# A change to a kernel

A Trainium2 kernel in raw Bass. Each change is traced through the code before it is run; then its result is given, and at the end why.

## The inputs

From the reference program:

~~~python
kernel_name = 'mk_xattn_ffn_d2_seqx_r8_3e7f0e'
~~~

The reference program's inputs, by name, type and shape:

~~~text
x: float32 [16, 128, 256]
ctx_2048: float32 [16, 128, 256]
L0_xattn_ssm_kernel: float32 [16, 256]
L0_xattn_D: float32 [16]
L0_ffn_gate_weight: float32 [16, 256]
L0_ffn_e_score_correction_bias: float32 [16]
L0_ffn_gate_w: float32 [16, 128, 256]
L0_ffn_up_w: float32 [16, 128, 256]
L0_ffn_down_w: float32 [16, 256, 128]
L0_ffn_sh_gate_w: float32 [256, 256]
L0_ffn_sh_up_w: float32 [256, 256]
L0_ffn_sh_down_w: float32 [256, 256]
L1_ffn_Wg: float32 [8, 256]
L1_ffn_W1: float32 [896, 256]
L1_ffn_W2: float32 [256, 896]
L1_ffn_W3: float32 [896, 256]
L1_ffn_A1: float32 [8, 32, 256]
L1_ffn_B1: float32 [8, 896, 32]
L1_ffn_A2: float32 [8, 32, 896]
L1_ffn_B2: float32 [8, 256, 32]
L1_ffn_A3: float32 [8, 32, 256]
L1_ffn_B3: float32 [8, 896, 32]
~~~

## The kernel

This version passes the check below. Parts that the changes do not touch are left out, as marked.

~~~python
import concourse.bass as bass
from concourse import mybir
from contextlib import ExitStack
FP32 = mybir.dt.float32
F32R = mybir.dt.float32r
BF16 = mybir.dt.bfloat16
FP16 = mybir.dt.float16
INT32 = mybir.dt.int32
ALU = mybir.AluOpType
ACT = mybir.ActivationFunctionType
AX = mybir.AxisListType
P = 128
BATCH = 16
SEQ = 128
DIM = 256
TOKENS = BATCH * SEQ
TILES = TOKENS // P
HALVES = DIM // P
EPS = 1e-5
HEADS = 16
# ... lines 21 to 27 stand in the diff
GROUP_T = 512
TOKEN_GROUPS = TOKENS // GROUP_T
EXPERTS = 16
GROUPS = 4
TOP_GROUPS = 2
TOP_EXPERTS = 4
ROUTED_SCALE = 2.5
SHARED_BLOCKS = 2
FBLOCKS = EXPERTS + SHARED_BLOCKS
MOE_COLS = 3 * DIM
SHARED_STEPS = TOKEN_GROUPS * SHARED_BLOCKS
# ... lines 39 to 46 stand in the diff
ROUTED_TILES = 2 * ROUTED_PAIRS
ROW = DIM + EXPERTS
ROW_SLOTS, Y_SLOTS = 8, 4
# ... lines 50 to 56 stand in the diff
CTX_SLOTS = 3
LORA_EXPERTS = 8
RANK = 32
# ... lines 60 to 63 left out
def build(nc, a, out):
    x_rows = a["x"].rearrange("(t p) d -> p t d", p=P)
    out_rows = out.rearrange("(t p) d -> p t d", p=P)
    kpad_dram = nc.dram_tensor("kpad_scratch", [HEADS, KPAD], FP32).ap()
# ... lines 68 to 74 stand in the diff
            def keep(name, shape, dt=FP32):
                return residual.enter_context(nc.sbuf_tensor(name, shape, dt))
            ident = keep("ident", [P, P])
            norm = (keep("stats", [P, TILES, 6]), keep("meanvar", [P, TILES, 2]), keep("rstd", [P, TILES]),
                    keep("minus_half", [P, TILES]))
            x_sb = keep("x_sb", [P, TILES, DIM])
            bias_sb, comb_idx = keep("bias_sb", [P, EXPERTS]), keep("comb_idx", [P, TILES, TOP_EXPERTS], INT32)
# ... lines 82 to 93 stand in the diff
            w = [keep(n, [P, LORA_CHUNKS, LORA_COLS], F32R) for n in ("lora_w_hi", "lora_w_lo")]
            with ExitStack() as memory:
                tail_phase(nc, memory, a, stage, slots_dram, out_rows, ident, x_sb, comb_idx, norm, *w, ctx_ring, banks)
CONV_STEPS = HEADS * CHUNKS
END_PAIRS = CHUNK_B * SEQ // (2 * P)
BACK_AT, TURN_AT, LOGITS_AT = ({first + 3 * e: e for e in range(END_PAIRS) if first + 3 * e < CONV_STEPS}
                               for first in (18, 22, 24))
# ... lines 101 to 124 stand in the diff
        def sem(name):
            return s.enter_context(nc.semaphore(name))
        kpad_zero, k_loaded, d_added, kpad_stored = map(sem, ("kpad_zero", "k_loaded", "d_added", "kpad_stored"))
        toeplitz_loaded = [sem(f"toeplitz_loaded{i}") for i in range(len(TOEPLITZ_PARTS))]
        x_loaded = [sem(f"x_loaded{i}") for i in range(QUARTERS)]
# ... lines 130 to 138 stand in the diff
        y_ready, turned, xt_copied, hi_done, lo_done, logits_done = map(sem, (
# ... lines 140 to 149 stand in the diff
        def _(sp):
# ... lines 151 to 159 stand in the diff
                    [1, P], [KPAD, end - first], [1, 2 * P]])).then_inc(toeplitz_loaded[part], 16)
            def load_stage(k):
                sp.dma_start(stage[:, k % STAGES, :], a["moe_weights"][W_ORDER[k]]).then_inc(staged[k % STAGES], 16)
            load_x(0)
            load_x(1)
            load_context(0)
            sp.wait_ge(kpad_stored, 16)
            load_toeplitz(0)
# ... lines 168 to 188 stand in the diff
        def _(pool):
            def find_rstd(tiles, step, n):
                nc.gpsimd.tensor_scalar_add(rstd[:, tiles], meanvar[:, tiles, 1], EPS).then_inc(step, 1)
# ... lines 192 to 196 left out
                nc.gpsimd.tensor_tensor(shift[:, tiles], shift[:, tiles], rstd[:, tiles], ALU.mult).then_inc(step, 1)
            def query_rstd(i):
                pool.wait_ge(q_mv, i + 1)
                find_rstd(slice(4 * i, 4 * i + 4), q_rstd, 3 * i)
            def end_rstd(e):
# ... lines 202 to 215 stand in the diff
            nc.gpsimd.memset(minus_half[:, :], -0.5)
            pool.wait_ge(ident_done, 1)
            nc.gpsimd.affine_select(out=ident[:, :], in_=ident[:, :], compare_op=ALU.not_equal, fill=1.0,
                                    base=0, pattern=[[-1, P]], channel_multiplier=1).then_inc(ident_done, 1)
            query_rstd(0)
            query_rstd(1)
            for n, (h, c) in enumerate(CONV_ORDER):
                if n in QUERY_RSTD_AT:
# ... lines 224 to 243 stand in the diff
                end_rstd(e)
        @block.scalar
        def _(act):
            def normalize(tiles, pair, done):
                for k, t in enumerate(tiles):
                    last = nc.scalar.activation(y[:, pair % Y_PAIRS, k, :], x_sb[:, t, :], ACT.Identity,
                                                bias=shift[:, t:t + 1], scale=rstd[:, t:t + 1])
                last.then_inc(done, 1)
# ... lines 252 to 265 stand in the diff
                    act.wait_ge(turned, e - Y_PAIRS + 1)
                    act.wait_ge(y_stored[e % Y_PAIRS], 16 * (e // Y_PAIRS))
# ... lines 268 to 304 stand in the diff
                if e + 1 < PAIRS_T:
                    end_rows(e + 1)
                x_columns(e)
# ... lines 308 to 314 stand in the diff
                    for k in range(2):
                        last = nc.tensor.transpose(q_banks[p % 4][:, (2 * c + k) * P:(2 * c + k + 1) * P],
# ... lines 317 to 347 stand in the diff
                if e >= 1:
                    pe.wait_ge(xt_copied, e)
                else:
                    pe.wait_ge(q_copied, PAIRS_T)
# ... lines 352 to 356 left out
            def logits(e):
                if e == 0:
                    pe.wait_ge(gate_loaded, 32)
                pe.wait_ge(xt_copied, e + 1)
                for k in range(2):
# ... lines 362 to 368 stand in the diff
            for p in range(FIRST_HALF):
                turn_queries(p)
            for n in range(CONV_STEPS):
# ... lines 372 to 379 left out
                conv(n)
            logits(FIRST_HALF - 1)
# ... lines 382 to 388 stand in the diff
            for e in range(FIRST_HALF + 1, PAIRS_T):
                turn_rows(e)
                logits(e - 1)
            logits(PAIRS_T - 1)
        @block.vector
        def _(dve):
            def query_stats(i):
                dve.wait_ge(x_loaded[i], 16)
                for t in range(4 * i, 4 * i + 4):
                    nc.vector.bn_stats(stats[:, t, :], x_sb[:, t, :]).then_inc(q_stats, 1)
# ... lines 399 to 402 left out
            def query_rows(p):
                dve.wait_ge(q_rstd, 3 * (p // 2) + 2)
                if p >= Y_PAIRS:
                    dve.wait_ge(q_transposed, p - Y_PAIRS + 1)
                for k in range(2):
                    t = 2 * p + k
                    last = nc.vector.tensor_scalar(y[:, p % Y_PAIRS, k, :], x_sb[:, t, :], meanvar[:, t, 0:1],
                                                   rstd[:, t:t + 1], ALU.subtract, ALU.mult)
                last.then_inc(q_ready, 1)
            def add_attention(e):
                tiles = slice(2 * e, 2 * e + 2)
                dve.wait_ge(att_turned, e + 1)
                nc.vector.tensor_tensor(x_sb[:, tiles, :], x_sb[:, tiles, :],
                                        back_bank(e)[:, :].rearrange("p (t d) -> p t d", t=2),
                                        ALU.add).then_inc(x_added, 1)
            def end_stats(e):
                dve.wait_ge(x_added, e + 1)
                for t in (2 * e, 2 * e + 1):
                    last = nc.vector.bn_stats(stats[:, t, :], x_sb[:, t, :])
                last.then_inc(stats_done, 1)
            def end_mean(e):
                dve.wait_ge(stats_done, e + 1)
# ... lines 425 to 440 stand in the diff
                if n in QUERY_STATS_AT:
                    query_stats(QUERY_STATS_AT[n])
                if n in BACK_AT:
                    add_attention(BACK_AT[n])
# ... lines 445 to 465 stand in the diff
                add_attention(e)
# ... lines 467 to 473 stand in the diff
    return ((a_hi, b_hi), (a_hi, b_lo), (a_lo, b_hi))
def shared_products(nc, banks, w_hi, w_lo, x_hi, x_lo, m, which):
    n, token = EXPERTS + m % SHARED_BLOCKS, m // SHARED_BLOCKS * GROUP_T
    for g in which:
# ... lines 478 to 484 stand in the diff
    return last
def pick_first_max(dve_step, nc, values, shape, order, scratch):
    top, hit, top_hit = scratch
    top_wide, top_hit_wide = top.unsqueeze(2).broadcast_to(shape), top_hit.unsqueeze(2).broadcast_to(shape)
    dve_step(nc.vector.reduce_max(top, values, axis=AX.X))
    dve_step(nc.vector.tensor_tensor(hit, values, top_wide, ALU.is_equal))
    dve_step(nc.vector.tensor_tensor(hit, hit, order, ALU.mult))
    dve_step(nc.vector.reduce_max(top_hit, hit, axis=AX.X))
# ... lines 493 to 502 left out
def moe_phase(nc, memory, a, y_dram, slots_dram, ident, x_sb, bias_sb, comb_idx, x_hi, x_lo, w_hi, w_lo, ctx_ring,
              banks):
    def sb(name, shape, dt=FP32):
        return memory.enter_context(nc.sbuf_tensor(name, shape, dt))
    T, E, G, PER = TILES, EXPERTS, GROUPS, EXPERTS // GROUPS
    N_PICKS, h_cols = T * TOP_EXPERTS, 2 * P
    with nc.sbuf_tensor("lane_hot", [P, N_PICKS, P], FP16) as lane_hot:
# ... lines 510 to 513 left out
    with nc.sbuf_tensor("lora_stage_early", [P, STAGE_SLOTS, W_COLS], FP32) as lora_stage:
# ... lines 515 to 524 left out
    picked, slot = sb("picked", [P, T, E], BF16), sb("slot", [P, T, E])
# ... lines 526 to 532 left out
    tiles_of, tile_end, tile_start = (sb(n, [P, E]) for n in ("tiles_of", "tile_end", "tile_start"))
    tile_nums, tile_expert = sb("tile_nums", [P, ROUTED_TILES]), sb("tile_expert", [P, ROUTED_TILES])
# ... lines 535 to 543 stand in the diff
    gate_banks, up_banks, out_banks = banks[0:2], banks[2:4], banks[4:6]
    rank_bank, table_bank = banks[6], banks[7]
    turn_banks, gu_banks, y_banks, ht_bank = banks[0:2], banks[2:4], banks[4:6], banks[6]
    w_flat = [w[:, :, :].rearrange("p n c -> p (n c)") for w in (w_hi, w_lo)]
    with ExitStack() as s:
        def sem(name):
            return s.enter_context(nc.semaphore(name))
        order_done, sigmoid_done, step, picked_ready, weights_ready, weights_stored = map(sem, (
# ... lines 552 to 559 stand in the diff
        gathered = [sem(f"gathered{i}") for i in range(ROW_SLOTS // 2)]
        y_stored = [sem(f"y_stored{i}") for i in range(Y_SLOTS)]
        turned, xt_low, w_mul, w_found = map(sem, ("turned", "xt_low", "w_mul", "w_found"))
        h_turned, ht_high, ht_low, y_copied, ctx_loaded = map(sem, (
            "h_turned", "ht_high", "ht_low", "y_copied", "ctx_loaded"))
        lora_staged = sem("lora_staged_early")
        block = s.enter_context(nc.Block())
        def spread(v, block, width):
            return v[:, block * HOT_TILES:(block + 1) * HOT_TILES, 0:TOP_EXPERTS].unsqueeze(3).broadcast_to(
                [P, HOT_TILES, TOP_EXPERTS, width])
        def ids(v, width):
            return v[:, :].unsqueeze(1).unsqueeze(1).broadcast_to([P, HOT_TILES, TOP_EXPERTS, width])
# ... lines 572 to 588 stand in the diff
            for b in range(CTX_SLOTS):
                load_ctx(sp, a, ctx_ring, b, ctx_loaded)
            sp.wait_ge(table_done, HOT_BLOCKS)
            sp.wait_ge(offsets_ready, 1)
            for k in range(STAGE_SLOTS):
                sp.dma_start(lora_stage[:, k, :], lora_unit(a, k)).then_inc(lora_staged, 16)
            for q in range(ROUTED_PAIRS):
                sp.wait_ge(y_copied, q + 1)
# ... lines 597 to 599 left out
            for i in range(Y_SLOTS):
                sp.wait_ge(y_stored[i], 16 * (ROUTED_PAIRS // Y_SLOTS))
            sp.wait_ge(ctx_loaded, 32 * CTX_SLOTS)
            sp.wait_ge(lora_staged, 16 * STAGE_SLOTS)
        @block.tensor
        def _(pe):
# ... lines 606 to 609 left out
            def shared_down(m):
                n, first, last_one = EXPERTS + m % SHARED_BLOCKS, m % 2 == 0, m % 2 == 1
# ... lines 612 to 614 left out
                for t in range(GROUP_T // P):
                    rows = slice(t * P, (t + 1) * P)
# ... lines 617 to 660 left out
            def turn_rows(q):
# ... lines 662 to 664 left out
                else:
                    pe.wait_ge(prod_done, SHARED_STEPS)
                for c in range(HALVES):
                    for k in range(2):
                        last = nc.tensor.transpose(turn_banks[q % 2][:, (2 * c + k) * P:(2 * c + k + 1) * P],
# ... lines 670 to 677 stand in the diff
                for k in range(2):
                    for c in range(HALVES):
                        rows = slice((2 * c + k) * P, (2 * c + k + 1) * P)
                        w = [v[:, bass.ds(offset[q][k] + c * DIM, DIM)] for v in w_flat]
# ... lines 682 to 684 left out
                last.then_inc(gu_done, 1)
# ... lines 686 to 693 left out
            def down(q):
# ... lines 695 to 699 left out
                for k in range(2):
                    rows = slice(k * P, (k + 1) * P)
# ... lines 702 to 721 left out
        def _(act_eng):
            def silu_of(m):
                if m >= SHARED_EARLY:
                    act_eng.wait_ge(gu_done, m + 1 - SHARED_EARLY)
                nc.scalar.activation(silu[:, m % 2, :], gate_banks[m % 2][:, :], ACT.Silu).then_inc(silu_done, 1)
            def shared_high_part(m):
                act_eng.wait_ge(prod_done, m + 1)
                if m >= 2:
                    act_eng.wait_ge(down_done, m - 1)
                nc.scalar.copy(act_hi[:, m % 2, :], act[:, m % 2, :]).then_inc(hi_done, 1)
            nc.scalar.activation(scores[:, :, :], banks[7][:, 0:T * E].rearrange("p (t e) -> p t e", e=E),
                                 ACT.Sigmoid).then_inc(sigmoid_done, 1)
            silu_of(0)
            for m in range(SHARED_STEPS):
# ... lines 736 to 746 stand in the diff
                    act_eng.wait_ge(down_done, of_pairs(q - 1))
                nc.scalar.copy(ht_hi[:, q % 2, :], ht_bank[:, (q % 2) * DIM:(q % 2 + 1) * DIM]).then_inc(ht_high, 1)
            def rows_high(q):
                act_eng.wait_ge(turned, q + 1)
                if q >= 2:
                    act_eng.wait_ge(gu_done, of_pairs(q - 1) - SHARED_EARLY)
                else:
                    act_eng.wait_ge(down_done, SHARED_STEPS)
                nc.scalar.copy(xt_hi[:, q % 2, :], turn_banks[q % 2][:, :]).then_inc(hi_done, 1)
            def y_copy(q):
                act_eng.wait_ge(down_done, of_pairs(q + 1))
                if q >= Y_SLOTS:
                    act_eng.wait_ge(y_stored[q % Y_SLOTS], 16 * (q // Y_SLOTS))
                nc.scalar.copy(y_out[:, q % Y_SLOTS, :], y_banks[q % 2][:, :]).then_inc(y_copied, 1)
            def gate_silu(q):
                act_eng.wait_ge(gu_done, of_pairs(q + 1) - SHARED_EARLY)
                if q >= 2:
                    act_eng.wait_ge(prod_done, of_pairs(q - 1))
# ... lines 765 to 777 left out
        def _(pool):
# ... lines 779 to 797 left out
            for m in range(SHARED_STEPS):
                pool.wait_ge(hi_done, m + 1)
                if m >= 2:
# ... lines 801 to 813 stand in the diff
                    pool.wait_ge(w_mul, (i - ROW_SLOTS) // 2 + 1)
                nc.gpsimd.indirect_dma_start(
                    out=rows_in[:, i % ROW_SLOTS, :], out_offset=None, in_=y_dram[:, :],
                    in_offset=bass.IndirectOffsetOnAxis(ap=slot_token[:, i:i + 1], axis=0))\
                  .then_inc(gathered[i // 2 % (ROW_SLOTS // 2)], 16)
        @block.vector
        def _(dve):
# ... lines 821 to 886 left out
            def add_to_x(g):
                dve.wait_ge(down_done, SHARED_BLOCKS * (g + 1))
                for o in range(2):
                    rows = x_sb[:, 4 * g + 2 * o:4 * g + 2 * o + 2, :]
# ... lines 891 to 919 left out
            def lane_hots(block):
                nc.vector.tensor_tensor(hot_rows(lane_hot, block), ids(lanes, P), spread(lane_of, block, P),
                                        ALU.is_equal).then_inc(lane_hit, 1)
            def tile_hots(block):
                nc.vector.tensor_tensor(hot_rows(tile_hot, block), ids(tile_ids, ROUTED_TILES),
                                        spread(tile_of, block, ROUTED_TILES), ALU.is_equal).then_inc(tile_hit, 1)
                dve.wait_ge(tile_hit, block + 1)
                for u in range(block * HOT_TILES, (block + 1) * HOT_TILES):
                    rows = slice(u * TOP_EXPERTS, (u + 1) * TOP_EXPERTS)
                    nc.vector.tensor_scalar_mul(tile_hot[:, rows, :], tile_hot[:, rows, :], token_ids[:, u:u + 1])\
                      .then_inc(hot_ready, 1)
# ... lines 931 to 956 left out
            expert_weights()
            tile_ranges()
# ... lines 959 to 978 stand in the diff
                dve.wait_ge(ht_high, q + 1)
                if q >= 2:
                    dve.wait_ge(down_done, of_pairs(q - 1))
                nc.vector.tensor_tensor(ht_lo[:, q % 2, :], ht_bank[:, (q % 2) * DIM:(q % 2 + 1) * DIM],
                                        ht_hi[:, q % 2, :].bitcast(FP32), ALU.subtract).then_inc(ht_low, 1)
            def weight_products(q):
                dve.wait_ge(gathered[q % (ROW_SLOTS // 2)], 32 * (2 * q // ROW_SLOTS + 1))
                slot0 = 2 * q % ROW_SLOTS
                nc.vector.tensor_tensor(row_w[:, q % 2, :, :], rows_in[:, slot0:slot0 + 2, DIM:ROW],
                                        is_expert[:, 2 * q:2 * q + 2, :], ALU.mult).then_inc(w_mul, 1)
            def slot_weights(q):
                dve.wait_ge(w_mul, q + 1)
                nc.vector.reduce_sum(slot_w[:, q % 2, :], row_w[:, q % 2, :, :], axis=AX.X).then_inc(w_found, 1)
            def rows_low(q):
                dve.wait_ge(hi_done, of_pairs(q + 1))
                if q >= 2:
                    dve.wait_ge(gu_done, of_pairs(q - 1) - SHARED_EARLY)
                nc.vector.tensor_tensor(xt_lo[:, q % 2, :], turn_banks[q % 2][:, :],
                                        xt_hi[:, q % 2, :].bitcast(FP32), ALU.subtract).then_inc(xt_low, 1)
            def hidden(q):
# ... lines 999 to 1002 left out
                for k in range(2):
                    cols = slice(k * P, (k + 1) * P)
# ... lines 1005 to 1020 left out
def load_ctx(sp, a, ctx_ring, b, loaded):
    slot = b % CTX_SLOTS
# ... lines 1023 to 1027 left out
TG = 2
GT = TG * P
# ... lines 1030 to 1034 left out
ROW_TILES = 2
STAGE_SLOTS, W_COLS = 4, LORA_COLS // 2
# ... lines 1037 to 1045 left out
def tail_phase(nc, memory, a, stage, slots_dram, out_rows, ident, x_sb, comb_idx, norm, w_hi, w_lo, ctx_ring, banks):
    stats, meanvar, rstd, minus_half = norm
    def sb(name, shape, dt=FP32):
        return memory.enter_context(nc.sbuf_tensor(name, shape, dt))
    T, E = TILES, LORA_EXPERTS
# ... lines 1051 to 1057 left out
    x_t = sb("lora_x_t", [P, HALVES, GT])
    x_hi, x_lo = (sb(n, [P, 2, HALVES, GT], F32R) for n in ("lora_x_hi", "lora_x_lo"))
    gate_sb, order = sb("lora_gate", [P, HALVES, E]), sb("lora_order", [P, E])
# ... lines 1061 to 1073 left out
    with ExitStack() as s:
        def sem(name):
            return s.enter_context(nc.semaphore(name))
        ctx_loaded = [sem(f"ctx_loaded{i}") for i in range(CTX_SLOTS)]
        staged = [sem(f"lora_staged{i}") for i in range(STAGE_SLOTS)]
        gathered = [sem(f"gathered{t}") for t in range(ROW_TILES)]
        hi_split, lo_split, gate_loaded, order_done, ident_cast, stored = map(sem, (
# ... lines 1081 to 1084 left out
        att_done, x_added, stats_done, mv_done, rstd_step, z_ready, turned, xt_copied, x_hi_done, x_low = map(
            sem, ("att_done", "x_added", "stats_done", "mv_done", "rstd_step", "z_ready", "turned", "xt_copied",
                  "x_hi_done", "x_low"))
        logits_done, exp_ready, probs_exp, step, picks_ready, masks_spread, rw_spread, masks_copied, rw_copied = map(
            sem, ("logits_done", "exp_ready", "probs_exp", "step", "picks_ready", "masks_spread", "rw_spread",
                  "masks_copied", "rw_copied"))
        a_done, am_mul, am_hi_done, am_lo_dve, am_lo_pool = map(sem, (
            "a_done", "am_mul", "am_hi_done", "am_lo_dve", "am_lo_pool"))
        first_done, second_done, silu_done, prod_done, weighted, both_done, hi_done, lo_done, down_done = map(sem, (
# ... lines 1094 to 1503 left out
            def normalize(G):
                dve.wait_ge(att_rstd, 3 * (G + 1))
                if G >= 1:
                    dve.wait_ge(scores_done, TG * G)
                for k in range(TG):
                    b = TG * G + k
                    nc.vector.tensor_scalar(y[:, k, :], x_sb[:, b, :], meanvar[:, b, 0:1], rstd[:, b:b + 1],
                                            ALU.subtract, ALU.mult).then_inc(y_ready, 1)
# ... lines 1512 to 1738 left out
~~~

## The check

Each version is built for the chip and then run in the instruction-level simulator with its race detector on. The run must end, and the outputs must be finite and agree with the reference within bounds. A version can fail by a data race, a semaphore race, a deadlock, NaN or inf, wrong values, a read of memory that it has not written, or a refusal by the build. The simulator fills memory that was never written with NaN and refuses most reads of bytes that still belong to an earlier tile.

## Change 1, to the kernel above

~~~diff
--- before.py
+++ after.py
@@ -21,7 +21,6 @@
 HEAD_DIM = 8
 CHUNK_B = 8
 CHUNKS = BATCH // CHUNK_B
-PAIRS = CHUNK_B * HEAD_DIM * HEAD_DIM
 KPAD = 3 * P
 KV_SLOTS, CONV_SETS = 3, 2
 CONV_ORDER = [(h, c) for c in range(CHUNKS) for h in range(HEADS)]
@@ -39,8 +38,7 @@
 SHARED_EARLY = 1
 LAG = 2
 W_ORDER = [EXPERTS + n for n in range(SHARED_BLOCKS)] + list(range(EXPERTS))
-SPLIT_EARLY = HEADS // 2
-STAGES, LATE_STAGES = 4, 2
+STAGES = 2
 BIG = 1e30
 SENTINELS = 8 - TOP_EXPERTS
 ROUTED_PAIRS = (TOKENS * TOP_EXPERTS // P + EXPERTS) // 2
@@ -50,7 +48,7 @@
 RANK_STEP = 2
 HOT_TILES = 4
 HOT_BLOCKS = TILES // HOT_TILES
-LANE_ORDER = (0, 2, 1, 3)
+LANE_ORDER = (0, 1, 2, 3)
 LOAD_PAIRS = 10
 ROUNDING = 1.5 * 2 ** 23
 SOFTMAX_SCALE = DIM ** -0.5
@@ -68,7 +66,8 @@
     y_dram = nc.dram_tensor("y_scratch", [TOKENS, ROW], FP32).ap()
     slots_dram = nc.dram_tensor("slots_scratch", [ROUTED_TILES * P, DIM], FP32).ap()
     with ExitStack() as whole:
-        banks = [whole.enter_context(nc.psum_tensor(f"bank{i}", [P, 512], FP32)) for i in range(8)]
+        psum = whole.enter_context(nc.psum_tensor("psum", [P, 8, 512], FP32))
+        banks = [psum[:, i, :] for i in range(8)]
         def far(name, shape, dt=F32R):
             return whole.enter_context(nc.sbuf_tensor(name, shape, dt, side="right"))
         with ExitStack() as residual:
@@ -82,12 +81,9 @@
             with ExitStack() as layer:
                 def parts(name, shape):
                     return [layer.enter_context(nc.sbuf_tensor(name + part, shape, F32R)) for part in ("_hi", "_lo")]
-                with ExitStack() as place:
-                    place.enter_context(nc.sbuf_tensor("early_w_place", [P, SPLIT_EARLY - SHARED_BLOCKS, MOE_COLS], F32R))
-                    early_stage = place.enter_context(nc.sbuf_tensor("early_stage", [P, STAGES, MOE_COLS], FP32))
                 w = parts("moe_w", [P, FBLOCKS, MOE_COLS])
                 with ExitStack() as memory:
-                    x_parts = first_phase(nc, memory, a, x_rows, kpad_dram, y_dram, ident, x_sb, bias_sb, norm, early_stage, *w, banks)
+                    x_parts = first_phase(nc, memory, a, x_rows, kpad_dram, y_dram, ident, x_sb, bias_sb, norm, *w, psum, banks)
                 ctx_ring = far("ctx_ring", [P, CTX_SLOTS, 2 * DIM], FP32)
                 with ExitStack() as memory:
                     stage = moe_phase(nc, memory, a, y_dram, slots_dram, ident, x_sb, bias_sb, comb_idx, *x_parts, *w, ctx_ring, banks)
@@ -101,24 +97,35 @@
 RSTD_AT, LOW_AT = ({first + 3 * e: e for e in range(END_PAIRS) if first + 3 * e < CONV_STEPS} for first in (22, 25))
 QUERY_STATS_AT, QUERY_RSTD_AT = {2: 2, 4: 3}, {6: 2, 8: 3}
 QUERY_TURNS_AT = {7: (4, 5), 9: (6, 7)}
-def first_phase(nc, memory, a, x_rows, kpad_dram, y_dram, ident, x_sb, bias_sb, norm, stage, w_hi, w_lo, banks):
+HALF_HEAD = HEAD_DIM // 2
+OWN, KV_COLS = HALF_HEAD * HALF_HEAD, HALF_HEAD * (HALF_HEAD + HEAD_DIM)
+ALL_COLS = HEAD_DIM * HEAD_DIM
+CHUNK_T = CHUNK_B * SEQ
+LOWS_AT = {5 + 2 * k if k < 3 else 11 + 5 * (k - 3) // 4: k for k in range(FBLOCKS)}
+def distinct(n):
+    return n % 2 == 1
+def token_cols(v, first, count):
+    at = first % CHUNK_T
+    return v[:, first // CHUNK_T, :, at:at + count]
+def first_phase(nc, memory, a, x_rows, kpad_dram, y_dram, ident, x_sb, bias_sb, norm, w_hi, w_lo, psum, banks):
     stats, meanvar, rstd, minus_half = norm
-    PAIRS_T, QUARTERS, Y_PAIRS = TILES // 2, 4, 3
-    FIRST_HALF = PAIRS_T // CHUNKS
+    PAIRS_T, QUARTERS, Y_PAIRS, X_SLOTS = TILES // 2, 4, 3, 3
+    FIRST_HALF, DVE_ROWS = PAIRS_T // CHUNKS, 3
     with ExitStack() as own:
         def sb(name, shape, dt=FP32, **where):
             return own.enter_context(nc.sbuf_tensor(name, shape, dt, **where))
         toeplitz = sb("toeplitz", [P, HEADS, 2 * P], side="right")
-        ctx_t, q_t = sb("ctx_t", [P, HALVES, TOKENS]), sb("q_t", [P, HALVES, TOKENS])
+        ctx_t, q_t = (sb(name, [P, CHUNKS, HALVES, CHUNK_T]) for name in ("ctx_t", "q_t"))
         y = sb("y", [P, Y_PAIRS, 2, DIM])
-        kv = sb("kv", [P, KV_SLOTS, HALVES, PAIRS])
-        prod = sb("prod", [P, 2, PAIRS])
+        kv = sb("kv", [P, KV_SLOTS, HALVES * CHUNK_B, ALL_COLS])
+        prod = sb("prod", [P, HALVES * CHUNK_B, HEAD_DIM, HEAD_DIM])
         with nc.sbuf_tensor("kpad", [HEADS, KPAD], FP32) as kpad:
             pass
-        x_t = sb("moe_x_t", [P, 2, HALVES, 2 * P])
+        x_t = sb("moe_x_t", [P, X_SLOTS, HALVES, 2 * P])
+        stage = sb("stage", [P, STAGES, MOE_COLS])
         gate_sb, shift = sb("moe_gate", [P, HALVES, EXPERTS]), sb("shift", [P, TILES])
         d_col, warm = sb("d_col", [HEADS, 1]), sb("sigmoid_warm", [P, 1])
-    x_hi, x_lo = (memory.enter_context(nc.sbuf_tensor(name, [P, HALVES, TOKENS], F32R))
+    x_hi, x_lo = (memory.enter_context(nc.sbuf_tensor(name, [P, CHUNKS, HALVES, CHUNK_T], F32R))
                   for name in ("moe_x_hi", "moe_x_lo"))
     TOEPLITZ_PARTS = ((0, 2), (2, HEADS // 2), (HEADS // 2, HEADS))
     with ExitStack() as s:
@@ -130,9 +137,9 @@
         ctx_loaded = [sem(f"ctx_loaded{c}") for c in range(CHUNKS)]
         ident_done, gate_loaded = sem("ident_done"), sem("gate_loaded")
         q_stats, q_mv, q_rstd = map(sem, ("q_stats", "q_mv", "q_rstd"))
-        q_ready, q_transposed, q_copied = map(sem, ("q_ready", "q_transposed", "q_copied"))
+        q_ready, later_q_ready, q_transposed, q_copied = map(sem, ("q_ready", "later_q_ready", "q_transposed", "q_copied"))
         kv_ready, conv_done, prod_ready, reduced = map(sem, ("kv_ready", "conv_done", "prod_ready", "reduced"))
-        hi_split, lo_split = sem("hi_split"), sem("lo_split")
+        hi_split, first_low, lo_split = map(sem, ("hi_split", "first_low", "lo_split"))
         staged = [sem(f"staged{i}") for i in range(STAGES)]
         att_turned, x_added, stats_done, mv_done, rstd_step = map(sem, (
             "att_turned", "x_added", "stats_done", "mv_done", "rstd_step"))
@@ -140,10 +147,14 @@
             "y_ready", "turned", "xt_copied", "hi_done", "lo_done", "logits_done"))
         shared_done = sem("shared_done")
         y_stored = [sem(f"y_stored{i}") for i in range(Y_PAIRS)]
-        conv_banks, q_banks = banks[0:4], banks[4:8]
+        q_banks = banks[4:8]
         back_banks, turn_bank, logit_bank = [banks[b] for b in (4, 5, 1, 3)], banks[6], banks[7]
-        wide = [P, CHUNK_B, HEAD_DIM, HEAD_DIM]
         block = s.enter_context(nc.Block())
+        def by_batch(v):
+            return v.rearrange("p m t -> p (m t)").rearrange("p (n t) -> p n t", t=SEQ)
+        def conv_out(n):
+            return psum[:, 2 * (n % CONV_SETS):2 * (n % CONV_SETS) + 2, :].rearrange("p m c -> p (m c)")\
+                .rearrange("p (n c) -> p n c", n=HALVES * CHUNK_B)
         def back_bank(e):
             return back_banks[e % 2] if e < FIRST_HALF else back_banks[e - FIRST_HALF]
         @block.sync
@@ -151,9 +162,9 @@
             def load_x(i):
                 sp.dma_start(x_sb[:, 4 * i:4 * i + 4, :], x_rows[:, 4 * i:4 * i + 4, :]).then_inc(x_loaded[i], 16)
             def load_context(c):
-                tokens = slice(c * CHUNK_B * SEQ, (c + 1) * CHUNK_B * SEQ)
+                tokens = slice(c * CHUNK_T, (c + 1) * CHUNK_T)
                 for h in range(HALVES):
-                    sp.dma_start(ctx_t[:, h, tokens], a["ctx_t"][h, :, tokens]).then_inc(ctx_loaded[c], 16)
+                    sp.dma_start(ctx_t[:, c, h, :], a["ctx_t"][h, :, tokens]).then_inc(ctx_loaded[c], 16)
             def load_toeplitz(part):
                 first, end = TOEPLITZ_PARTS[part]
                 sp.dma_start(toeplitz[:, first:end, :], bass.AP(kpad_dram.tensor, first * KPAD, [
@@ -168,21 +179,20 @@
             load_toeplitz(1)
             load_x(2)
             load_x(3)
+            load_toeplitz(2)
             load_stage(0)
             load_stage(1)
-            load_toeplitz(2)
-            load_stage(2)
-            load_stage(3)
             load_context(1)
             sp.dma_start(gate_sb[:, :, :], a["moe_gate"]).then_inc(gate_loaded, 16)
             sp.dma_start(bias_sb[:, :], a["moe_bias"].partition_broadcast(P)).then_inc(gate_loaded, 16)
-            for k in range(STAGES, SPLIT_EARLY):
-                sp.wait_ge(lo_split, k - STAGES + 1)
+            for k in range(STAGES, FBLOCKS):
+                sp.wait_ge(hi_split, 2 * (k - STAGES) + 1)
                 load_stage(k)
             for e in range(PAIRS_T):
                 sp.wait_ge(y_ready, e + 1)
                 sp.dma_start(y_dram.rearrange("(t p) d -> p t d", p=P)[:, 2 * e:2 * e + 2, 0:DIM],
                              y[:, (PAIRS_T + e) % Y_PAIRS, :, :]).then_inc(y_stored[e % Y_PAIRS], 16)
+            sp.wait_ge(lo_split, 16 * (FBLOCKS - 1))
             for i in range(Y_PAIRS):
                 sp.wait_ge(y_stored[i], 16 * len(range(i, PAIRS_T, Y_PAIRS)))
         @block.gpsimd
@@ -202,14 +212,13 @@
                 pool.wait_ge(mv_done, e + 1)
                 find_rstd(slice(2 * e, 2 * e + 2), rstd_step, 3 * e)
             def weights_low(k):
-                pool.wait_ge(hi_split, k + 1)
-                nc.gpsimd.tensor_tensor(w_lo[:, W_ORDER[k], :], stage[:, k % STAGES, :],
-                                        w_hi[:, W_ORDER[k], :].bitcast(FP32), ALU.subtract).then_inc(lo_split, 1)
+                pool.wait_ge(hi_split, 2 * k + 2)
+                nc.gpsimd.dma_start(w_lo[:, W_ORDER[k], :], a["moe_weights"][W_ORDER[k]], accum_op=ALU.add)\
+                  .then_inc(lo_split if k else first_low, 16)
             def x_low(e):
                 pool.wait_ge(hi_done, e + 1)
-                cols = slice(2 * P * e, 2 * P * (e + 1))
-                nc.gpsimd.tensor_tensor(x_lo[:, :, cols], x_t[:, e % 2, :, :], x_hi[:, :, cols].bitcast(FP32),
-                                        ALU.subtract).then_inc(lo_done, 1)
+                nc.gpsimd.tensor_tensor(token_cols(x_lo, 2 * P * e, 2 * P), x_t[:, e % X_SLOTS, :, :],
+                                        token_cols(x_hi, 2 * P * e, 2 * P).bitcast(FP32), ALU.subtract).then_inc(lo_done, 1)
             nc.gpsimd.memset(kpad[:, 0:P - 1], 0.0)
             nc.gpsimd.memset(kpad[:, P - 1 + DIM:KPAD], 0.0).then_inc(kpad_zero, 1)
             nc.gpsimd.memset(ident[:, :], 0.0).then_inc(ident_done, 1)
@@ -224,20 +233,22 @@
                     query_rstd(QUERY_RSTD_AT[n])
                 if n in RSTD_AT:
                     end_rstd(RSTD_AT[n])
-                if n % 4 == 2:
-                    weights_low(n // 4)
+                if n in LOWS_AT:
+                    weights_low(LOWS_AT[n])
                 if n in LOW_AT:
                     x_low(LOW_AT[n])
                 if h == 0:
                     pool.wait_ge(ctx_loaded[c], 16 * HALVES)
                 if n >= KV_SLOTS:
                     pool.wait_ge(conv_done, n - KV_SLOTS + 1)
-                for m in range(HALVES):
-                    feat = ctx_t[:, m, :].rearrange("p (b t) -> p b t", t=SEQ)[
-                        :, c * CHUNK_B:(c + 1) * CHUNK_B, bass.ds(h * HEAD_DIM, HEAD_DIM)]
+                feat = by_batch(ctx_t[:, c, :, :])[:, :, h * HEAD_DIM:(h + 1) * HEAD_DIM]
+                low, high = feat[:, :, 0:HALF_HEAD], feat[:, :, HALF_HEAD:HEAD_DIM]
+                for first, rows, columns in (((0, low, low), (OWN, feat, high)) if distinct(n) else ((0, feat, feat),)):
+                    shape = [P, HALVES * CHUNK_B, rows.shape[-1], columns.shape[-1]]
                     last = nc.gpsimd.tensor_tensor(
-                        kv[:, n % KV_SLOTS, m, :].rearrange("p (b j i) -> p b j i", j=HEAD_DIM, i=HEAD_DIM),
-                        feat.unsqueeze(2).broadcast_to(wide), feat.unsqueeze(3).broadcast_to(wide), ALU.mult)
+                        kv[:, n % KV_SLOTS, :, first:first + shape[2] * shape[3]].rearrange(
+                            "p n (i j) -> p n i j", j=shape[3]),
+                        rows.unsqueeze(3).broadcast_to(shape), columns.unsqueeze(2).broadcast_to(shape), ALU.mult)
                 last.then_inc(kv_ready, 1)
             x_low(FIRST_HALF - 1)
             for e in range(FIRST_HALF, PAIRS_T):
@@ -252,14 +263,16 @@
             def query_rows(p):
                 act.wait_ge(q_rstd, 3 * (p // 2 + 1))
                 act.wait_ge(q_transposed, p - Y_PAIRS + 1)
-                normalize((2 * p, 2 * p + 1), p, q_ready)
+                normalize((2 * p, 2 * p + 1), p, later_q_ready)
             def query_copy(p):
                 act.wait_ge(q_transposed, p + 1)
-                nc.scalar.copy(q_t[:, :, p * 2 * P:(p + 1) * 2 * P],
+                nc.scalar.copy(token_cols(q_t, 2 * P * p, 2 * P),
                                q_banks[p % 4][:, :].rearrange("p (c t) -> p c t", c=HALVES)).then_inc(q_copied, 1)
             def weights_high(k):
                 act.wait_ge(staged[k % STAGES], 16 * (k // STAGES + 1))
                 nc.scalar.copy(w_hi[:, W_ORDER[k], :], stage[:, k % STAGES, :]).then_inc(hi_split, 1)
+                act.wait_ge(hi_split, 2 * k + 1)
+                nc.scalar.mul(w_lo[:, W_ORDER[k], :], w_hi[:, W_ORDER[k], :].bitcast(FP32), -1.0).then_inc(hi_split, 1)
             def end_rows(e):
                 act.wait_ge(rstd_step, 3 * (e + 1))
                 if e >= Y_PAIRS:
@@ -268,37 +281,40 @@
                 normalize((2 * e, 2 * e + 1), PAIRS_T + e, y_ready)
             def x_columns(e):
                 act.wait_ge(turned, e + 1)
-                if e >= 2:
-                    act.wait_ge(lo_done, e - 1)
-                    act.wait_ge(logits_done, e - 1)
-                nc.scalar.copy(x_t[:, e % 2, :, :], turn_bank[:, :].rearrange("p (c t) -> p c t", c=HALVES))\
+                if e >= X_SLOTS:
+                    act.wait_ge(lo_done, e - X_SLOTS + 1)
+                    act.wait_ge(logits_done, e - X_SLOTS + 1)
+                nc.scalar.copy(x_t[:, e % X_SLOTS, :, :], turn_bank[:, :].rearrange("p (c t) -> p c t", c=HALVES))\
                   .then_inc(xt_copied, 1)
+            def x_high(e):
                 act.wait_ge(xt_copied, e + 1)
-                nc.scalar.copy(x_hi[:, :, 2 * P * e:2 * P * (e + 1)], x_t[:, e % 2, :, :]).then_inc(hi_done, 1)
+                nc.scalar.copy(token_cols(x_hi, 2 * P * e, 2 * P), x_t[:, e % X_SLOTS, :, :]).then_inc(hi_done, 1)
             act.dma_start(kpad[:, P - 1:P - 1 + DIM], a["ssm_kernel"]).then_inc(k_loaded, 16)
             act.dma_start(d_col[:, :], a["D"]).then_inc(k_loaded, 16)
             act.wait_ge(kpad_zero, 1)
             act.wait_ge(d_added, 1)
             act.dma_start(kpad_dram, kpad[:, :]).then_inc(kpad_stored, 16)
-            for p in range(FIRST_HALF):
+            query_copy(0)
+            query_rows(3)
+            for p in range(1, FIRST_HALF):
                 query_copy(p)
-            for k in range(STAGES):
-                weights_high(k)
-            weights_high(4)
+            weights_high(0)
+            weights_high(1)
             query_rows(4)
             query_rows(5)
+            weights_high(2)
             query_rows(6)
             query_copy(4)
             query_copy(5)
             query_rows(7)
-            weights_high(5)
             query_copy(6)
             query_copy(7)
-            weights_high(6)
-            weights_high(7)
+            for k in range(3, FBLOCKS):
+                weights_high(k)
             for e in range(FIRST_HALF):
                 end_rows(e)
                 x_columns(e)
+                x_high(e)
             nc.scalar.activation(warm[:, :], minus_half[:, 0:1], ACT.Sigmoid)
             end_rows(FIRST_HALF)
             for e in range(FIRST_HALF, PAIRS_T):
@@ -308,7 +324,10 @@
         @block.tensor
         def _(pe):
             def turn_queries(p):
-                pe.wait_ge(q_ready, p + 1)
+                if p < DVE_ROWS:
+                    pe.wait_ge(q_ready, p + 1)
+                else:
+                    pe.wait_ge(later_q_ready, p - DVE_ROWS + 1)
                 if p >= 4:
                     pe.wait_ge(q_copied, p - 3)
                 for c in range(HALVES):
@@ -317,31 +336,33 @@
                                                    y[:, p % Y_PAIRS, k, c * P:(c + 1) * P], ident[:, :])
                 last.then_inc(q_transposed, 1)
             def conv(n):
-                (h, c), slot, banks_of = CONV_ORDER[n], n % KV_SLOTS, n % CONV_SETS
+                (h, c), slot = CONV_ORDER[n], n % KV_SLOTS
                 for part, (first, _) in enumerate(TOEPLITZ_PARTS):
                     if c == 0 and h == first:
                         pe.wait_ge(toeplitz_loaded[part], 16)
                 pe.wait_ge(kv_ready, n + 1)
                 if n >= CONV_SETS:
-                    pe.wait_ge(prod_ready, HALVES * (n - CONV_SETS + 1))
-                own, both = conv_banks[2 * banks_of:2 * banks_of + 2]
+                    pe.wait_ge(prod_ready, n - CONV_SETS + 1)
+                cols = slice(0, KV_COLS if distinct(n) else ALL_COLS)
+                own, both = (conv_out(n)[:, m * CHUNK_B:(m + 1) * CHUNK_B, cols] for m in range(HALVES))
+                first, second = (kv[:, slot, m * CHUNK_B:(m + 1) * CHUNK_B, cols] for m in range(HALVES))
                 same, across = toeplitz[:, h, 0:P], toeplitz[:, h, P:2 * P]
-                nc.tensor.matmul(own[:, :], same, kv[:, slot, 0, :], start=True, stop=True)
-                nc.tensor.matmul(both[:, :], across, kv[:, slot, 0, :], start=True, stop=False)
-                nc.tensor.matmul(both[:, :], same, kv[:, slot, 1, :], start=False, stop=True).then_inc(conv_done, 1)
+                nc.tensor.matmul(own, same, first, start=True, stop=True)
+                nc.tensor.matmul(both, across, first, start=True, stop=False)
+                nc.tensor.matmul(both, same, second, start=False, stop=True).then_inc(conv_done, 1)
             def attention_back(e):
                 if e < FIRST_HALF:
                     pe.wait_ge(q_copied, PAIRS_T)
-                    pe.wait_ge(reduced, HALVES * HEADS)
+                    pe.wait_ge(reduced, HEADS)
                     if e >= 2:
                         pe.wait_ge(x_added, e - 1)
                 else:
-                    pe.wait_ge(reduced, HALVES * CONV_STEPS)
+                    pe.wait_ge(reduced, CONV_STEPS)
                     pe.wait_ge(x_added, FIRST_HALF)
                 for k in range(2):
                     for c in range(HALVES):
                         last = nc.tensor.transpose(back_bank(e)[:, (2 * k + c) * P:(2 * k + c + 1) * P],
-                                                   q_t[:, c, (2 * e + k) * P:(2 * e + k + 1) * P], ident[:, :])
+                                                   token_cols(q_t, (2 * e + k) * P, P)[:, c, :], ident[:, :])
                 last.then_inc(att_turned, 1)
             def turn_rows(e):
                 pe.wait_ge(y_ready, e + 1)
@@ -362,7 +383,7 @@
                     t = 2 * e + k
                     for c in range(HALVES):
                         last = nc.tensor.matmul(logit_bank[:, t * EXPERTS:(t + 1) * EXPERTS],
-                                                x_t[:, e % 2, c, k * P:(k + 1) * P], gate_sb[:, c, :],
+                                                x_t[:, e % X_SLOTS, c, k * P:(k + 1) * P], gate_sb[:, c, :],
                                                 start=(c == 0), stop=(c == HALVES - 1))
                 last.then_inc(logits_done, 1)
             pe.wait_ge(ident_done, 2)
@@ -382,7 +403,7 @@
             for e in range(FIRST_HALF, PAIRS_T):
                 attention_back(e)
             pe.wait_ge(lo_done, 2)
-            pe.wait_ge(lo_split, 1)
+            pe.wait_ge(first_low, 16)
             shared_products(nc, banks, w_hi, w_lo, x_hi, x_lo, 0, (0,))
             turn_rows(FIRST_HALF)
             shared_products(nc, banks, w_hi, w_lo, x_hi, x_lo, 0, (1,)).then_inc(shared_done, 1)
@@ -425,16 +446,17 @@
                 for t in (2 * e, 2 * e + 1):
                     last = nc.vector.bn_aggr(meanvar[:, t, :], stats[:, t, :])
                 last.then_inc(mv_done, 1)
-            def x_low(e):
+            def x_parts(e):
+                dve.wait_ge(xt_copied, e + 1)
+                x, hi, lo = x_t[:, e % X_SLOTS, :, :], token_cols(x_hi, 2 * P * e, 2 * P), token_cols(x_lo, 2 * P * e, 2 * P)
+                nc.vector.tensor_copy(hi, x).then_inc(hi_done, 1)
                 dve.wait_ge(hi_done, e + 1)
-                cols = slice(2 * P * e, 2 * P * (e + 1))
-                nc.vector.tensor_tensor(x_lo[:, :, cols], x_t[:, e % 2, :, :], x_hi[:, :, cols].bitcast(FP32),
-                                        ALU.subtract).then_inc(lo_done, 1)
+                nc.vector.tensor_tensor(lo, x, hi.bitcast(FP32), ALU.subtract).then_inc(lo_done, 1)
             dve.wait_ge(k_loaded, 32)
             nc.vector.tensor_tensor(kpad[:, P - 1:P], kpad[:, P - 1:P], d_col[:, :], ALU.add).then_inc(d_added, 1)
             query_stats(0)
             query_stats(1)
-            for p in range(FIRST_HALF):
+            for p in range(DVE_ROWS):
                 query_rows(p)
             dve.wait_ge(q_copied, FIRST_HALF)
             for n, (h, c) in enumerate(CONV_ORDER):
@@ -445,21 +467,25 @@
                 if n == HEADS:
                     dve.wait_ge(q_copied, PAIRS_T)
                 dve.wait_ge(conv_done, n + 1)
-                query = [q_t[:, m, :].rearrange("p (b t) -> p b t", t=SEQ)[
-                    :, c * CHUNK_B:(c + 1) * CHUNK_B, h * HEAD_DIM:(h + 1) * HEAD_DIM] for m in range(HALVES)]
-                for m in range(HALVES):
-                    if n >= 1:
-                        dve.wait_ge(reduced, HALVES * (n - 1) + m + 1)
-                    nc.vector.tensor_tensor(
-                        prod[:, m, :].rearrange("p (b j i) -> p b j i", j=HEAD_DIM, i=HEAD_DIM),
-                        conv_banks[2 * (n % CONV_SETS) + m][:, :].rearrange("p (b j i) -> p b j i", j=HEAD_DIM, i=HEAD_DIM),
-                        query[m].unsqueeze(2).broadcast_to(wide), ALU.mult).then_inc(prod_ready, 1)
+                query, out, width = by_batch(q_t[:, c, :, :])[:, :, h * HEAD_DIM:(h + 1) * HEAD_DIM], conv_out(n), HALVES * CHUNK_B
+                if n >= 1:
+                    dve.wait_ge(reduced, n)
+                low, high = slice(0, HALF_HEAD), slice(HALF_HEAD, HEAD_DIM)
+                everything = slice(0, HEAD_DIM)
+                parts = ((everything, everything, out.rearrange("p n (j i) -> p n j i", i=HEAD_DIM)),)
+                if distinct(n):
+                    parts = ((low, low, out[:, :, 0:OWN].rearrange("p n (j i) -> p n j i", i=HALF_HEAD)),
+                             (low, high, out[:, :, OWN:2 * OWN].rearrange("p n (j i) -> p n j i", i=HALF_HEAD)),
+                             (high, everything, out[:, :, OWN:KV_COLS].rearrange("p n (i j) -> p n j i", j=HALF_HEAD)))
+                for j, i, y_ji in parts:
+                    shape = [P, width, j.stop - j.start, i.stop - i.start]
+                    last = nc.vector.tensor_tensor(prod[:, :, j, i], y_ji,
+                                                   query[:, :, i].unsqueeze(2).broadcast_to(shape), ALU.mult)
+                last.then_inc(prod_ready, 1)
                 if n in BACK_AT:
                     end_stats(BACK_AT[n])
-                for m in range(HALVES):
-                    dve.wait_ge(prod_ready, HALVES * n + m + 1)
-                    nc.vector.reduce_sum(query[m], prod[:, m, :].rearrange(
-                        "p (b j i) -> p b j i", j=HEAD_DIM, i=HEAD_DIM), axis=AX.X).then_inc(reduced, 1)
+                dve.wait_ge(prod_ready, n + 1)
+                nc.vector.reduce_sum(query, prod[:, :, :, :], axis=AX.X).then_inc(reduced, 1)
                 if n in BACK_AT:
                     end_mean(BACK_AT[n])
             for e in range(FIRST_HALF, PAIRS_T):
@@ -467,7 +493,7 @@
                 end_stats(e)
                 end_mean(e)
             for e in range(FIRST_HALF, PAIRS_T):
-                x_low(e)
+                x_parts(e)
     return x_hi, x_lo
 def split_products(hi_lo_a, hi_lo_b):
     (a_hi, a_lo), (b_hi, b_lo) = hi_lo_a, hi_lo_b
@@ -478,7 +504,7 @@
         for c in range(HALVES):
             cols = slice(c * DIM + g * P, c * DIM + (g + 1) * P)
             w = w_hi[:, n, cols], w_lo[:, n, cols]
-            x = x_hi[:, c, token:token + GROUP_T], x_lo[:, c, token:token + GROUP_T]
+            x = [token_cols(v, token, GROUP_T)[:, c, :] for v in (x_hi, x_lo)]
             for k, (wp, xp) in enumerate(split_products(w, x)):
                 last = nc.tensor.matmul(banks[2 * g + m % 2][:, :], wp, xp, start=(c == 0 and k == 0),
                                         stop=(c == HALVES - 1 and k == 2))
@@ -535,9 +561,6 @@
     w_offset, slot_token = sb("w_offset", [P, ROUTED_TILES], INT32), sb("slot_token", [P, ROUTED_TILES], INT32)
     row_w, slot_w = sb("row_w", [P, 2, 2, E]), sb("slot_w", [P, 2, 2])
     rows_in = sb("rows_in", [P, ROW_SLOTS, ROW])
-    stage = rows_in[:, :, :].rearrange("p s d -> p (s d)")[:, 0:LATE_STAGES * MOE_COLS].rearrange(
-        "p (s c) -> p s c", s=LATE_STAGES)
-    late = W_ORDER[SPLIT_EARLY:]
     silu, act = (sb(n, [P, 2, GROUP_T]) for n in ("moe_silu", "moe_act"))
     act_hi, act_lo = (sb(n, [P, 2, GROUP_T], F32R) for n in ("moe_act_hi", "moe_act_lo"))
     xt_hi, xt_lo = act_hi, act_lo
@@ -552,8 +575,6 @@
             "order_done", "sigmoid_done", "step", "picked_ready", "weights_ready", "weights_stored"))
         gu_done, silu_done, prod_done, hi_done, lo_done, down_done, x_added = map(sem, (
             "gu_done", "silu_done", "prod_done", "hi_done", "lo_done", "down_done", "x_added"))
-        hi_split, lo_split = map(sem, ("hi_split", "lo_split"))
-        staged = [sem(f"staged{i}") for i in range(LATE_STAGES)]
         ranks_done, tile_hit, hot_ready, table_done, offsets_ready, table_ready = map(sem, (
             "ranks_done", "tile_hit", "hot_ready", "table_done", "offsets_ready", "table_ready"))
         lane_hit = sem("lane_hit")
@@ -572,17 +593,11 @@
         def hot_rows(v, block):
             rows = slice(block * HOT_TILES * TOP_EXPERTS, (block + 1) * HOT_TILES * TOP_EXPERTS)
             return v[:, rows, :].rearrange("p (t k) i -> p t k i", k=TOP_EXPERTS)
-        def late_splits(m):
-            return range(m * len(late) // SHARED_STEPS, (m + 1) * len(late) // SHARED_STEPS)
         STEPS_ROUTED = ROUTED_PAIRS + 4
         def of_pairs(q):
             return SHARED_STEPS + q
         @block.sync
         def _(sp):
-            for k, n in enumerate(late):
-                if k >= LATE_STAGES:
-                    sp.wait_ge(hi_split, 2 * (k - LATE_STAGES) + 1)
-                sp.dma_start(stage[:, k % LATE_STAGES, :], a["moe_weights"][n]).then_inc(staged[k % LATE_STAGES], 16)
             sp.wait_ge(weights_ready, 1)
             sp.dma_start(y_dram.rearrange("(t p) d -> p t d", p=P)[:, :, DIM:ROW], weights[:, :, :])\
               .then_inc(weights_stored, 16)
@@ -670,8 +685,6 @@
                                                    rows_in[:, (2 * q + k) % ROW_SLOTS, c * P:(c + 1) * P], ident[:, :])
                 last.then_inc(turned, 1)
             def gate_up(q):
-                if q == 0:
-                    pe.wait_ge(lo_split, 16 * len(late))
                 pe.wait_ge(xt_low, q + 1)
                 if q >= 2:
                     pe.wait_ge(prod_done, of_pairs(q - 1))
@@ -736,11 +749,6 @@
                 if m + 1 < SHARED_STEPS:
                     silu_of(m + 1)
                 shared_high_part(m)
-                for k in late_splits(m):
-                    act_eng.wait_ge(staged[k % LATE_STAGES], 16 * (k // LATE_STAGES + 1))
-                    nc.scalar.copy(w_hi[:, late[k], :], stage[:, k % LATE_STAGES, :]).then_inc(hi_split, 1)
-                    act_eng.wait_ge(hi_split, 2 * k + 1)
-                    nc.scalar.mul(w_lo[:, late[k], :], w_hi[:, late[k], :].bitcast(FP32), -1.0).then_inc(hi_split, 1)
             def hidden_high(q):
                 act_eng.wait_ge(h_turned, q + 1)
                 if q >= 2:
@@ -801,13 +809,8 @@
                     pool.wait_ge(down_done, m - 1)
                 nc.gpsimd.tensor_tensor(act_lo[:, m % 2, :], act[:, m % 2, :], act_hi[:, m % 2, :].bitcast(FP32),
                                         ALU.subtract).then_inc(lo_done, 1)
-                for k in late_splits(m):
-                    pool.wait_ge(hi_split, 2 * k + 2)
-                    nc.gpsimd.dma_start(w_lo[:, late[k], :], a["moe_weights"][late[k]], accum_op=ALU.add)\
-                      .then_inc(lo_split, 16)
             pool.wait_ge(table_ready, 1)
             pool.wait_ge(weights_stored, 16)
-            pool.wait_ge(hi_split, 2 * len(late))
             for i in range(ROUTED_TILES):
                 if i >= ROW_SLOTS:
                     pool.wait_ge(turned, (i - ROW_SLOTS) // 2 + 1)
@@ -959,20 +962,20 @@
             shared_product(4)
             slots()
             shared_product(5)
-            dve.wait_ge(gu_done, SHARED_STEPS - 2 - SHARED_EARLY)
+            dve.wait_ge(gu_done, SHARED_STEPS // 2 - SHARED_EARLY)
             add_to_x(1)
             lane_hots(0)
             shared_product(6)
             tile_hots(0)
-            lane_hots(2)
+            lane_hots(1)
             shared_product(7)
             add_to_x(2)
             tile_hots(1)
+            tile_hots(2)
             dve.wait_ge(gu_done, SHARED_STEPS - SHARED_EARLY)
-            lane_hots(1)
-            tile_hots(2)
+            lane_hots(2)
+            tile_hots(3)
             lane_hots(3)
-            tile_hots(3)
             tile_experts()
             add_to_x(3)
             def hidden_low(q):
~~~

### Trace

1. Hunks in order.
 - `PAIRS` removed. `STAGES` goes 4 to 2. `LANE_ORDER` goes to (0,1,2,3).
 - Eight PSUM tensors become one `psum` with `banks` as slices.
 - `early_stage` disappears; `psum` is passed to `first_phase`.
 - `ctx_t`, `q_t`, `x_hi`, `x_lo` become chunk-major. `kv` and `prod` are reshaped. `x_t` gets three slots and `stage` moves into `own`.
 - New semaphores `later_q_ready` and `first_low`.
 - SP loads all 18 weight blocks. Pool forms `w_lo` by an accumulating DMA. Act adds a multiply by -1.
 - Query pair 3 moves to Act; `x_high` is split off; DVE gets `x_parts`.
 - Convolution columns shrink to 48 on odd steps, and one inc per step replaces two.
 - `moe_phase` loses its late splits, their waits and the `rows_in` staging view. The hot-table order and one `gu_done` wait change.

2. Space, left side, per partition. Residual: 512+384+128+64+64+16384+64+256 = 17856. `moe_w`: 2·55296 = 110592, total 128448. `ctx_t` and `q_t` 32768, `y` 6144, `kv` 12288, `prod` 4096, `x_t` 6144, `stage` 6144: total 196032. `gate_sb` 128, `shift` 64, two 4-byte columns: 196232. `toeplitz` on the right adds 16384: 212616. The limit is about 208 KiB, and even 64-byte rounding of the two small columns gives 212736. It fits, narrowly.

3. Aliases. `own` closes before `x_hi`, `x_lo`, so `x_hi` lies exactly on `ctx_t` and `x_lo` on `q_t`. Does an early `x_hi` write hit live context? Pairs 0..3 cover chunk 0 only, read by Pool for n<16. `x_high(0)` follows `turned`, hence `y_ready`, hence `rstd_step` from Pool at n=22. Pairs 4..7 depend on `end_rstd(4)`, issued after the last `kv`. `x_lo` of pair e covers exactly the `q_t` columns transposed by `attention_back(e)`, which precedes `x_added`. Closed.

4. Symmetric products. Odd n: columns 0..15 hold low×low, 16..47 hold `feat`×high as [8,4]. DVE reads 0:16 as (j i), 16:32 as j low, i high, and 16:48 as "(i j)" giving j high, i all. The three writes fill 16+16+32 = 64 entries of `prod`; the outer product is symmetric, so values agree. Even n uses all 64. Matmul outputs are 8×48 or 8×64 columns, beginning at element 0 or 512 of the pair, so each stays in one bank. `both` uses start then accumulate in its own bank.

5. Can PE overwrite a bank being read? `conv(n)` waits `prod_ready` ≥ n-1, the inc of the last multiply of step n-2; Vector is strict FIFO by the Trainium skill's TensorE page. n=2 needs 1, n=31 needs 30. DVE spans banks {0,1} or {2,3} while PE fills the other set. One DVE instruction reading several banks is allowed by the advanced-details page. `reduced` gives 16 for chunk 0 and 32 at the end, matching the new waits; `dve.wait_ge(reduced, n)` protects `prod`.

6. Weights. `hi_split` is raised only by Act: block k's copy gives 2k+1, the multiply 2k+2. `load_stage(2)` waits 1, `load_stage(3)` waits 3, `load_stage(17)` waits 31: each is the copy that last read the slot. Pool waits 2k+2 before accumulating w onto -w_hi, giving w-w_hi. An accumulating DMA is issued from GpSimd, as the DMA page demands, and no other DMA touches that block. `lo_split` collects 17 DMAs and only the full 272 is awaited; `first_low` has a single DMA, for block 16, which product 0 uses. No partial count is trusted.

7. `LOWS_AT`: 5,7,9, then k=3 at 11, 4 at 12, 7 at 16, 17 at 28. Eighteen distinct keys, all below 32.

8. Does Pool block Act? At n=5 it needs `hi_split` 2, at 7 it needs 4; Act does blocks 0 and 1 before `query_rows(4)`. At n=9 it needs 6: Act passes rows 4 and 5 with `q_rstd` 9 (issued at n=6) and `q_transposed` 2 and 3. At n=11 it needs 8: Act must pass `query_copy(7)`, for which PE turns pairs 6 and 7 at step 9; `kv` 9 and 10 are already issued. At n=25 Pool awaits `x_high(0)`, after Act's blocks 3..17, which depend on SP loads and Act alone. PE at 22 may await `y_ready` on the same chain. No cycle.

9. Query split: Act row 3 waits `q_rstd` 6 and `q_transposed` 1, freeing y slot 0. PE waits `later_q_ready` p-2: 1 for p=3, 5 for p=7, with rows issued in that order. Closed.

10. `hi_done` now has two raisers, Act for 0..3 and DVE for 4..7. Can DVE's inc satisfy Pool's wait for 4? Pool finishes that wait in `x_low(3)` before issuing `end_rstd(4)`, on which `xt_copied` 5 depends. Ordered. `lo_done` follows the same chain.

11. `x_t` slots: e=3 waits `lo_done` 1 and `logits_done` 1 for slot 0; e=7 waits 5 and 5 for slot 1, last held by e=4. DVE reaches `x_parts(4)` after `add_attention(7)`, whose transposes PE issues earlier. No stall for ever.

12. Hot tables. `lane_hot` is 16384 bytes, 4096 per block, apparently at the base of the phase, on `x_hi`. Chunk-major bytes put chunk 0 in blocks 0 and 1. The wait is now `gu_done` 8//2-1 = 3, products 1..3, with product 0 done in the first phase: groups 0 and 1 are finished. Blocks 2 and 3 follow `gu_done` 7. `tile_hot` placement is left out; if FP16 over `x_lo`, blocks are 2560 bytes, so 0..2 end at 7680, below 8192, and block 3 comes after the last wait. PE's use of `LANE_ORDER` is left out; the DVE order equals it.

13. Removed moe waits guarded only the late splits; all `w_lo` DMAs now finish under SP's 272 wait in the first phase, and `rows_in` has no staging user left.

14. Weighing: no fault was found. The riskiest new accesses are the early hot tables over `x_hi` and `x_lo`, closed by the wait for `gu_done` 3 with the new layout, and the tight space, closed by the byte total. Remaining doubt lies in left-out users of the old layout or of `banks`. The forecast is a pass.

Verdict before the run: it passes the check (chance of passing: 85 in 100).

### Result

The version passed the check. It also gave the right result on a Trainium2 chip.

## Why change 1 passed

A near version deadlocked:

~~~text
DeadlockException: Deadlock detected!
simulate(): machine quiescent with 5 timeline(s) still parked — deadlock:
  Core 0: PL waits for ACT, ACT waits for PL.
  Core 0: PL is stuck at I-173 (DMACopy, kernel.py:219): hi_split (Sem126) is 6 and must be >= 8. ACT I-389 (TensorCopy, kernel.py:276) would add 1, but comes 8 instructions after I-377, where ACT is stuck; 29 more instructions would add to it.
  Core 0: ACT is stuck at I-377 (EventSemaphore, just before kernel.py:263): q_rstd (Sem117) is 9 and must be >= 12. PL I-178 (TensorScalarPtr, kernel.py:204) would add 1, but comes 3 instructions after I-173, where PL is stuck; 2 more instructions would add to it.
[cut]
~~~

From that version to this one:

~~~diff
--- before.py
+++ after.py
@@ -102,5 +102,5 @@
 ALL_COLS = HEAD_DIM * HEAD_DIM
 CHUNK_T = CHUNK_B * SEQ
-LOWS_AT = {3 + 3 * k // 2: k for k in range(FBLOCKS)}
+LOWS_AT = {5 + 2 * k if k < 3 else 11 + 5 * (k - 3) // 4: k for k in range(FBLOCKS)}
 def distinct(n):
     return n % 2 == 1
@@ -111,5 +111,5 @@
     stats, meanvar, rstd, minus_half = norm
     PAIRS_T, QUARTERS, Y_PAIRS, X_SLOTS = TILES // 2, 4, 3, 3
-    FIRST_HALF, STORES_FROM, DVE_ROWS = PAIRS_T // CHUNKS, 12, 3
+    FIRST_HALF, DVE_ROWS = PAIRS_T // CHUNKS, 3
     with ExitStack() as own:
         def sb(name, shape, dt=FP32, **where):
@@ -186,11 +186,8 @@
             sp.dma_start(gate_sb[:, :, :], a["moe_gate"]).then_inc(gate_loaded, 16)
             sp.dma_start(bias_sb[:, :], a["moe_bias"].partition_broadcast(P)).then_inc(gate_loaded, 16)
-            for k in range(STAGES, STORES_FROM):
+            for k in range(STAGES, FBLOCKS):
                 sp.wait_ge(hi_split, 2 * (k - STAGES) + 1)
                 load_stage(k)
             for e in range(PAIRS_T):
-                if STORES_FROM + e < FBLOCKS:
-                    sp.wait_ge(hi_split, 2 * (STORES_FROM + e - STAGES) + 1)
-                    load_stage(STORES_FROM + e)
                 sp.wait_ge(y_ready, e + 1)
                 sp.dma_start(y_dram.rearrange("(t p) d -> p t d", p=P)[:, 2 * e:2 * e + 2, 0:DIM],
@@ -302,21 +299,18 @@
             for p in range(1, FIRST_HALF):
                 query_copy(p)
-            for k in range(3):
-                weights_high(k)
+            weights_high(0)
+            weights_high(1)
             query_rows(4)
             query_rows(5)
+            weights_high(2)
             query_rows(6)
             query_copy(4)
             query_copy(5)
             query_rows(7)
-            weights_high(3)
             query_copy(6)
             query_copy(7)
-            for k in range(4, STORES_FROM):
+            for k in range(3, FBLOCKS):
                 weights_high(k)
             for e in range(FIRST_HALF):
-                if e < 3:
-                    weights_high(STORES_FROM + 2 * e)
-                    weights_high(STORES_FROM + 2 * e + 1)
                 end_rows(e)
                 x_columns(e)
~~~

The riskiest place is the pair of opposite waits between Pool and ACT around step 8. `query_rows(6)` waits `q_rstd` >= 3*(6//2+1) = 12, which only `query_rstd(3)` on Pool supplies, at n=8. `weights_high(3)` comes after `query_rows(6)` on ACT, so Pool must not wait for `hi_split` 8 before n=8.

The near version's `3 + 3 * k // 2` put `weights_low(3)` at n=7. Its message shows both sides: PL at the DMACopy with `hi_split` 6, needing 8, and ACT with `q_rstd` 9, needing 12. Each increment sits behind the other queue's blocked wait.

The new `LOWS_AT` gives 5, 7, 9, 11 for k=0..3. Pool issues `query_rstd(3)` at n=8 and asks for 8 only at n=11. By then kv steps 0 to 10 are issued, so PE can reach its turns at step 9, and ACT can pass `query_copy(7)` and reach `weights_high(3)`. Moving `weights_high(2)` behind `query_rows(5)` is also safe: Pool wants 6 at n=9, and `query_rows(4)` and `query_rows(5)` need `q_rstd` 9, issued at n=6, and `q_transposed` 2 and 3, as step 8 says. The rule is from the code: each queue issues in order, so a wait must not precede the work its raiser needs.

The trace in hindsight. The forecast was right. Step 8 decided it by examining the Pool and ACT queues, and the `kv` and turn conditions it gives are sound. It left out the wait that the near version's message shows: `query_rows(6)` needs `q_rstd` 12, raised by `query_rstd(3)` at n=8, before `weights_low(3)` at n=11. "Act must pass `query_copy(7)`" is true but does not close that edge. Recounted, one claim is false: step 13 says that all `w_lo` DMAs finish under SP's wait for 272, but that wait counts only the 17 DMAs on `lo_split`. The DMA for block 16 raises `first_low`, as step 6 says, and is awaited by PE's `pe.wait_ge(first_low, 16)`, also in the first phase, so the conclusion stands. The result settles the space doubt of step 2, whose total of 212616 bytes rested on a guessed allocator, and the left-out users of `banks`. Step 12 rested on left-out lines for where `tile_hot` lies and for PE's use of `LANE_ORDER`; the pass agrees with it.

To carry over. When a change moves waits within one in-order queue whose raiser also waits on that queue, list both queues' waits by loop step and check that every value awaited can be reached from work issued before the wait, including waits of neighbouring calls such as `query_rows(6)`.
